# A change to a kernel

A Trainium2 kernel in raw Bass. Each change is traced through the code before it is run; then its result is given, and at the end why.

## The inputs

From the reference program:

~~~python
kernel_name = 'mk_adaln_d1_jaxref_r8_a32c88'
~~~

The reference program's inputs, by name, type and shape:

~~~text
L0_attn_hidden_states: float32 [4, 512, 512]
L0_attn_Wq: float32 [4096, 512]
L0_attn_Wkr: float32 [512, 512]
L0_attn_Wdk: float32 [512, 512]
L0_attn_Wupk: float32 [512, 512]
L0_attn_Wupv: float32 [1024, 512]
L0_attn_Wo: float32 [512, 4096]
L0_ffn_router_weight: float32 [64, 512]
L0_ffn_router_bias: float32 [64]
L0_ffn_expert_bias: float32 [64, 512]
L0_c: float32 [4, 512]
L0_wmod: float32 [512, 3072]
~~~

## The kernel

This version passes the check below. Parts that the changes do not touch are left out, as marked.

~~~python
from contextlib import ExitStack
import numpy as np
import concourse.bass as bass
from concourse import mybir
F32 = mybir.dt.float32
F32R = mybir.dt.float32r
ALU = mybir.AluOpType
ACT = mybir.ActivationFunctionType
P = 128
BATCH, SEQ, HID = 4, 512, 512
HEADS, KV, HD = 32, 8, 128
GROUP = HEADS // KV
LOW = 64
ROPE_HALF = 32
EXPERTS = 64
CH = HID // P
QT = SEQ // P
TILES = BATCH * QT
UNITS = KV * BATCH
ALL = UNITS * GROUP
# ... lines 21 to 25 left out
CAUSAL = P * QT * (QT + 1) // 2
SCALE = 1.0 / float(np.sqrt(np.float32(HD)))
EPS = 1e-5
# ... lines 29 to 33 left out
FIRST_CHUNKS = ["wk", "wq0", "wv", "wq1", "wq2", "wq3"]
FIRST = len(FIRST_CHUNKS)
SUB = 32
SUBS = P // SUB
BY_PE = ALL - 1
PAIRS = (ALL - 2) // 2
UPPER, LOWER = (2, 3), (0, 1)
TILE_ORDER = UPPER + LOWER
FFN_FROM = (AGAIN - SHARED + 1) * GROUP + 4
FFN_EVERY = 2
EXPERT_STEPS = [6, 12, 18, 26]
# ... lines 45 to 51 stand in the diff
MOD_PIECES = [0, 1, 2, 5, 3, 4]
GATE1_ROW, SHIFT2_ROW, SCALE2_ROW, GATE2_ROW, GATED_SHIFT_ROW, GATED_SCALE_ROW = range(6)
# ... lines 54 to 81 left out
def build(nc, A, out):
    ctx = ExitStack()
    with ctx:
        F_RING, W_RING = 5, 4
        base = (nc.sbuf_base + 63) // 64 * 64
        class Region:
            def __init__(self, start):
                self.at = start
            def take(self, name, shape, dt=F32):
                t = nc.alloc_sbuf_tensor_at(name, shape, dt, offset=self.at)
                self.at += (4 * int(np.prod(shape[1:])) + 31) // 32 * 32
                return t
# ... lines 94 to 103 left out
        hi_start = whole.at
# ... lines 105 to 120 left out
        OT = [whole.take(f"OT_{p}", [P, SEQ], F32R) for p in ("hi", "lo")]
# ... lines 122 to 142 left out
        small = [whole.take(f"small{i}", [P, 11]) for i in range(F_RING)]
# ... lines 144 to 147 left out
        hT_bytes = 4 * CH * SEQ
        after0 = Region(lo_start)
        router = after0.take("router", [P, CH, EXPERTS])
        logit, rest = ([after0.take(f"{n}{i}", [P, EXPERTS]) for i in range(W_RING)] for n in ("logit", "rest"))
# ... lines 152 to 173 left out
        assert after2.at <= lo_start + 3 * hT_bytes
        for tiles in (gate1, shift2, scale2):
            tiles.append(tiles[0])
        x_end = [gate1[1], shift2[1], scale2[1], Region(fourth[0]).take("x_end3", [P, HID])]
        x_in = stage[0]
        h2T_end = [Region(probs_at + 4 * HID * i).take(f"h2T_end{i}", [P, HID]) for i in range(2)]
        h2T_end += [Region(blocks_at + 4 * HID * i).take(f"h2T_end{2 + i}", [P, HID]) for i in range(2)]
        normal_end = [gate1[2], shift2[2], scale2[2], normal]
        under_h = [Region(at + SHARED * hT_bytes) for at in (hi_start, lo_start)]
        PT_late_raw = under_h[0].take("PT_late_raw", [P, CAUSAL])
# ... lines 184 to 189 stand in the diff
        wup_in = [Region(early.at).take("wup_in0", [P, CH, 2 * KVC])]
        wup_lo = [early.take("wup_lo0", [P, CH, 2 * KVC], F32R)]
        wup_in.append(Region(early.at).take("wup_in1", [P, CH, 2 * KVC]))
# ... lines 193 to 195 left out
        wdk_in = Region(early.at).take("wdk_in", [P, CH, HID])
        wdk = [wdk_hi, early.take("wdk_lo", [P, CH, HID], F32R)]
        assert early.at <= blocks_at
        modrow = Region(probs_at).take("modrow", [BATCH, 2, HID])
        under_blocks = Region(blocks_at)
# ... lines 201 to 219 left out
        bank = {n: ctx.enter_context(nc.psum_tensor(f"bank_{n}", [P, 512], F32))
# ... lines 221 to 235 left out
        LAST_UNIT = UNITS - 1
        def q_bank(t):
            return bank["pv" if t < 3 else "s3"]
        def kv_bank(u):
            return bank["o3" if u == 0 else "s2"]
        def heads_out(t):
            return [w[:] for w in (OT_late if moved(t) else OT_end)]
        def place_of(t):
            return slice(t % 2 * CAUSAL, (t % 2 + 1) * CAUSAL)
# ... lines 245 to 257 stand in the diff
            if moved(t):
                return ap.rearrange("p (i q a) -> p i q a", i=SUBS, a=SUB)[:, :, tiles[0]:tiles[-1] + 1]
            return ap[:, tiles[0] * P:(tiles[-1] + 1) * P]
        def last_in_order(ap, t, tiles):
            if moved(t):
                return ap.rearrange("p (q i a) -> p i q a", i=SUBS, a=SUB)[:, :, tiles[0]:tiles[-1] + 1]
            return ap[:, tiles[0] * P:(tiles[-1] + 1) * P]
        def pair_queries(ap):
            return ap.rearrange("p (i q a) -> p i q a", q=2, a=SUB)
        def pair_in_order(ap):
            return ap.rearrange("p (q i a) -> p i q a", q=2, a=SUB)
# ... lines 269 to 285 left out
        def sem(name):
            return ctx.enter_context(nc.semaphore(name))
# ... lines 288 to 303 left out
        d_out = [sem(f"d_out{i}") for i in range(F_RING)]
# ... lines 305 to 311 left out
        dve_tp, pool_t = sem("dve_tp"), sem("pool_t")
        dve_t = sem("dve_t")
# ... lines 314 to 316 left out
        dve_s, dve_ri, dve_r, dve_o = (sem("dve_s"), sem("dve_ri"),
                                                      sem("dve_r"), sem("dve_o"))
        pool_a, pool_q = sem("pool_a"), sem("pool_q")
        pe_t, act_e, dve_e = sem("pe_t"), sem("act_e"), sem("dve_e")
        pe_v, pe_k, pe_op = sem("pe_v"), sem("pe_k"), sem("pe_op")
        act_v, act_k = sem("act_v"), sem("act_k")
# ... lines 323 to 332 stand in the diff
            return QT * (t + 1) - qt
# ... lines 334 to 352 left out
        def ffn_tile(t):
            n, rest = divmod(t - FFN_FROM, FFN_EVERY)
# ... lines 355 to 357 left out
        def tensor_program(pe):
# ... lines 359 to 439 left out
            def scores(t, tiles, before=None, now=None):
# ... lines 441 to 449 left out
                for qt in tiles:
# ... lines 451 to 454 left out
                    if qt == 2 and before is not None:
                        tile_waits((bias, before - 2), last=EARLY_TILES - 1)
                    if qt == 1 and before is not None:
                        tile_waits((h2T_copy, before - 1), last=EARLY_TILES - 1)
                    if qt == 1 and now is not None:
                        tile_waits((wT_copy, now - 4), last=EARLY_TILES - 1)
# ... lines 461 to 464 left out
            def transpose_part(t, n):
                name, keys = T_PARTS[n]
# ... lines 467 to 472 stand in the diff
                            pe.wait_ge(act_norm, 2 * t + 2)
                        o = KEY_OFFSET[kb] - start + (qt - kb) * P
                        mm = pe.transpose(bank[name][:, o:o + P], row(t, qt)[:, kb * P:(kb + 1) * P], ident[:])
                mm.then_inc(pe_t, 1)
            def values_pair(p, tiles):
                t = 2 * p
# ... lines 479 to 491 stand in the diff
                    at = KEY_OFFSET[kb] // SUBS + (first - kb) * SUB
                    size = (last_key + 1 - first) * SUB
                    for n, (a, w) in enumerate(passes(v, PT)):
                        ps = w[:].rearrange("p (i k) -> p i k", i=2 * SUBS)[:, :, at:at + size]
# ... lines 496 to 502 stand in the diff
                for h in heads:
# ... lines 504 to 510 stand in the diff
                        o_at = (2 * (j - tiles[0]) + h % 2) * P
                        for n, (o, w) in enumerate(passes(OT_of(p, tiles), wo)):
                            mm = pe.matmul(bank[f"o{j}"][:], o[:, o_at:o_at + P], w[:, h, :],
                                           start=(h == 0 and n == 0), stop=(h == GROUP - 1 and n == 2))
                    if heads[1] == GROUP - 1:
                        mm.then_inc(pe_op, 1)
                    elif j == UPPER[-1]:
# ... lines 518 to 524 stand in the diff
                for kb in range(last_key + 1):
                    first = max(kb, tiles[0])
                    for n, (a, w) in enumerate(passes(v, parts_of(t))):
                        if moved(t):
                            to = last_bank(t)[:].rearrange("p (i k) -> p i k", i=SUBS)[:, :, first * SUB:
                                                                                       (last_key + 1) * SUB]
                            at = KEY_OFFSET[kb] // SUBS + (first - kb) * SUB
                            ps = w[:].rearrange("p (i k) -> p i k", i=SUBS)[:, :, at:at + (last_key + 1 - first) * SUB]
                        else:
                            at = KEY_OFFSET[kb] + (first - kb) * P
                            to = last_bank(t)[:, first * P:(last_key + 1) * P]
# ... lines 536 to 538 left out
            def out_last(t, j):
                h = t % GROUP
                pe.wait_ge(dve_o, head_done(t, LOWER if j in LOWER else UPPER))
                wait_weights(LAST_UNIT, f"wo{h}")
                for n, (o, w) in enumerate(passes(heads_out(t), wo)):
                    mm = pe.matmul(bank[f"o{j}"][:], o[:, j * P:(j + 1) * P], w[:, h, :],
                                   start=False, stop=(t == ALL - 2 and n == 2))
                if t == ALL - 2:
                    mm.then_inc(pe_op, 1)
            def ffn_transpose(i, ps):
                if 0 <= i < TILES:
                    pe.wait_ge(normed, i + 1)
                    for c in range(CH):
                        mm = pe.transpose(bank[ps][:, c * P:(c + 1) * P], normal_of(i)[:, c * P:(c + 1) * P], ident[:])
                    mm.then_inc(transposed, 1)
            def ffn_logits(i, ps):
                if 0 <= i < TILES:
                    pe.wait_ge(h2T_copy, i + 1)
                    pe.wait_ge(d_router, 32)
                    for c in range(CH):
                        mm = pe.matmul(bank[ps][:, 0:EXPERTS], h2T(i)[:, c * P:(c + 1) * P], router[:, c, :],
                                       start=(c == 0), stop=(c == CH - 1))
                    mm.then_inc(logits_done, 1)
            def ffn_weights_T(i, ps):
                if 0 <= i < TILES:
                    pe.wait_ge(w_lo, i + 1)
                    pe.transpose(bank[ps][:, 0:P], weight[i % W_RING][:].bitcast(F32), ident[:]).then_inc(wT, 1)
            def ffn_rows(i, ps):
                pe.wait_ge(h2T_copy, i + 1)
                pe.wait_ge(diagonals, 1)
                pe.wait_ge(dve_y, added(LAST_UNIT, i - EARLY_TILES))
                for c in range(CH):
                    at = slice(c * P, (c + 1) * P)
                    pe.matmul(bank[ps][:, at], h2T(i)[:, at], diagonal[:, c, :], start=(c == 0), stop=False)
            def ffn_mix(i, ps):
                if 0 <= i < TILES:
                    pe.wait_ge(wT_copy, i + 1)
                    if i % QT == 0:
                        pe.wait_ge(e_lo, i // QT + 1)
                    hi, lo = experts[i // QT % 2]
                    pe.matmul(bank[ps][:], weightT[i % W_RING][:], lo[:], start=(i < EARLY_TILES), stop=False)
                    pe.matmul(bank[ps][:], weightT[i % W_RING][:], hi[:], start=False, stop=True).then_inc(mix_done, 1)
            def tile_waits(*pairs, last=TILES - 1):
                for s, i in pairs:
                    if i >= 0:
                        pe.wait_ge(s, min(i, last) + 1)
# ... lines 585 to 663 left out
            pe.wait_ge(act_comb, COMBINED)
# ... lines 665 to 711 stand in the diff
                act.wait_ge(d_wdk, 16)
# ... lines 713 to 719 left out
            def combine(i):
# ... lines 721 to 723 left out
                act.activation(wc_out[i % 4][:], bank[COMBINE_BANKS[i]][:, 0:2 * KVC], ACT.Copy).then_inc(act_comb, 1)
# ... lines 725 to 742 left out
            def split_first(i):
                hi, _ = chunk_target(FIRST_CHUNKS[i])
                act.wait_ge(d_w[i % 2], first_landed(i))
                act.activation(hi, stage[i % 2][:], ACT.Copy).then_inc(act_w, 1)
            def split_chunk(g, i):
                name = CHUNKS[i]
                hi, _ = chunk_target(name)
# ... lines 750 to 774 left out
            def exponentials(t, half):
                m = t % 2
                for qt in HALVES[half]:
                    act.wait_ge(dve_s, score_read(t, qt))
                    ins = act.activation(row(t, qt), row(t, qt), ACT.Exp, bias=row_min[m][:, qt:qt + 1], scale=-1.0,
                                         accum_out=row_sum[m][:, qt:qt + 1])
                ins.then_inc(act_exp, 1)
            def normalise(t, half):
                act.wait_ge(dve_ri, 2 * t + half + 1)
# ... lines 784 to 786 left out
            def split_part_hi(n):
                at, size = part_range(n)
                act.wait_ge(pe_t, n + 1)
                act.activation(PT_end[0][:, at:at + size], bank[T_PARTS[n][0]][:, 0:size], ACT.Copy).then_inc(act_e, 1)
            def split_moved_hi(t):
                act.wait_ge(d_tr[t % 2], 16 * SUBS * (t // 2 + 1))
                if 1 < t < ALL - 2:
                    act.wait_ge(pe_pv, t // 2 * 2)
                for half in range(2):
                    at = slice(half * CAUSAL // 2, (half + 1) * CAUSAL // 2)
# ... lines 797 to 808 stand in the diff
                act.activation(last_in_order(heads_out(t)[0], t, tiles), last_queries(last_bank(t)[:], t, tiles),
                               ACT.Copy).then_inc(act_o, 1)
            def ffn_normal(i):
                if 0 <= i < TILES:
                    s = small[i % F_RING]
# ... lines 814 to 819 stand in the diff
                    else:
                        act.wait_ge(pe_qp, GROUP * last_unit(SHARED - 1) + GROUP)
                    act.activation(normal_of(i)[:], y[:, i, :], ACT.Identity, bias=s[:, 2:3], scale=s[:, 3:4]).then_inc(
                        normed, 1)
            def ffn_modulate(i, ps):
                if 0 <= i < TILES:
                    b = i // QT
                    act.wait_ge(transposed, i + 1)
                    act.wait_ge(d_modT, 48)
                    if 0 < i < EARLY_TILES:
                        act.wait_ge(logits_done, i)
                    if i == EARLY_TILES + 2:
                        act.wait_ge(d_tw[(ALL - 2) % 2], 16 * (ALL // 2))
                    for c in range(CH):
                        at = slice(c * P, (c + 1) * P)
                        ins = act.activation(h2T(i)[:, at], bank[ps][:, at], ACT.Identity,
                                             bias=modT_rows[:, 0, b, c:c + 1], scale=modT_rows[:, 1, b, c:c + 1])
                    ins.then_inc(h2T_copy, 1)
            def make_diagonal():
# ... lines 839 to 842 left out
                ins.then_inc(diagonals, 1)
            def ffn_exp(i):
                if 0 <= i < TILES:
                    s, w = small[i % F_RING], i % W_RING
                    act.wait_ge(bias, i + 1)
                    act.activation(logit[w][:], logit[w][:], ACT.Exp, bias=s[:, 4:5], scale=-1.0, accum_out=s[:, 6:7]).then_inc(
                        exp_done, 1)
            def ffn_weights_copy(i, ps):
                if 0 <= i < TILES:
                    act.wait_ge(wT, i + 1)
                    if i >= W_RING:
                        act.wait_ge(mix_done, i - W_RING + 1)
                    act.activation(weightT[i % W_RING][:], bank[ps][:, 0:P], ACT.Copy).then_inc(wT_copy, 1)
            def split_experts(b):
                act.wait_ge(folded, b + 1)
                act.activation(experts[b % 2][0][:], experts_in[b % 2][:], ACT.Copy).then_inc(e_hi, 1)
            def step(t):
# ... lines 860 to 866 stand in the diff
                if h % 2 == 0 and 0 < t < ALL - 2:
# ... lines 868 to 871 left out
                if n is not None:
                    ffn_exp(early(n - 3))
                exponentials(t + 1, 0)
                if h == 1:
                    v_split_hi(u)
# ... lines 877 to 882 stand in the diff
                normalise(t + 1, 1)
# ... lines 884 to 890 left out
                if n is not None:
                    ffn_modulate(early(n - 1), "s1")
# ... lines 893 to 959 left out
                act.wait_ge(s, 16 * (COMBINED // 4))
# ... lines 961 to 991 stand in the diff
                dve.wait_ge(pe_mod, j + 1)
# ... lines 993 to 997 left out
                elif j == 1:
                    dve.tensor_scalar(where, ps[0:BATCH, :], 1.0, None, ALU.add).then_inc(dve_mod, 1)
                elif j in (2, 3):
                    if j == 3:
                        dve.wait_ge(dve_mod, MOD_DONE[2])
                    dve.tensor_scalar(gate_a[:], ps[0:BATCH, :], 0.0, 2.0, ALU.is_ge, ALU.mult).then_inc(dve_mod, 1)
                    dve.wait_ge(dve_mod, MOD_READ[j] - 1)
                    dve.scalar_tensor_tensor(out=gate_b[:], in0=gate_a[:], scalar=-1.0, in1=ps[0:BATCH, :],
                                             op0=ALU.add, op1=ALU.mult).then_inc(dve_mod, 1)
# ... lines 1007 to 1081 left out
            def v_split_lo(u):
                dve.wait_ge(act_v, u + 1)
                hi, lo = v_parts
# ... lines 1085 to 1095 left out
            def invert_sums(t, half):
                m = t % 2
                dve.wait_ge(act_exp, 2 * t + half + 1)
                dve.reciprocal(row_inv[m][:, half_cols(half)], row_sum[m][:, half_cols(half)]).then_inc(dve_ri, 1)
            def split_part_lo(n):
                at, size = part_range(n)
                dve.wait_ge(act_e, n + 1)
                dve.tensor_tensor(PT_end[1][:, at:at + size], bank[T_PARTS[n][0]][:, 0:size],
                                  PT_end[0][:, at:at + size].bitcast(F32), ALU.subtract).then_inc(dve_e, 1)
            def transpose_blocks(t, tiles=QUERY_ORDER):
# ... lines 1106 to 1108 left out
                for qt in tiles:
                    if qt == 1:
                        dve.wait_ge(act_norm, 2 * t + 2)
                    keys = row(t, qt).rearrange("p (k j b) -> p k j b", j=SUBS, b=SUB)
                    whole_keys = min(qt + 1, 3)
                    ins = dve.transpose(blocks_v[:, qt:qt + 3 * whole_keys - 2:3], keys[:, 0:whole_keys])
                    if qt == 3:
# ... lines 1116 to 1123 stand in the diff
                    dve.tensor_tensor(lo[:, at], raw_of(t)[:, at], hi[:, at].bitcast(F32), ALU.subtract).then_inc(dve_t, 1)
# ... lines 1125 to 1131 stand in the diff
                dve.wait_ge(act_o, head_done(t, tiles))
                dve.tensor_tensor(last_in_order(lo, t, tiles), last_queries(last_bank(t)[:], t, tiles),
                                  last_in_order(hi.bitcast(F32), t, tiles), ALU.subtract).then_inc(dve_o, 1)
            def add_out(u, tiles=range(QT)):
                for j in tiles:
                    ps = bank[f"o{j}"]
                    i = place(u)[1] * QT + j
                    dve.wait_ge(pe_op, added(u, j) - 1)
                    dve.tensor_tensor(y[:, i, :], ps[:], y[:, i, :], ALU.add).then_inc(dve_y, 1)
            def gate_out(j):
                dve.wait_ge(pe_op, QT * LAST_UNIT + j + 1)
                dve.wait_ge(residual, j + 1)
                dve.tensor_tensor(x_end[j][:], bank[f"o{j}"][:], gate1[BATCH - 1][:], ALU.mult).then_inc(dve_y, 1)
            def ffn_x1(i):
                if 0 <= i < TILES:
                    if i < EARLY_TILES:
                        dve.wait_ge(gated, i + 1)
                        dve.wait_ge(d_xin, 16 * (i + 1))
                        add = x_in
                    else:
                        dve.wait_ge(dve_y, added(LAST_UNIT, i - EARLY_TILES))
                        add = x_end[i - EARLY_TILES]
# ... lines 1154 to 1163 left out
            def ffn_bias(i, ps):
                if 0 <= i < TILES:
                    s, w = small[i % F_RING], i % W_RING
                    dve.wait_ge(logits_done, i + 1)
                    if i >= W_RING:
                        dve.wait_ge(chosen, i - W_RING + 1)
                    dve.wait_ge(d_router, 32)
                    dve.tensor_tensor_reduce(logit[w][:], bank[ps][:, 0:EXPERTS], router_bias[:], -1.0, -LOWEST,
                                             ALU.add, ALU.min, s[:, 4:5]).then_inc(bias, 1)
# ... lines 1173 to 1185 left out
            def ffn_choose(i):
                if 0 <= i < TILES:
                    w = i % W_RING
                    dve.wait_ge(replaced, i + 1)
                    dve.tensor_tensor(rest[w][:], logit[w][:], rest[w][:], ALU.subtract).then_inc(chosen, 1)
            def ffn_weigh(i):
                if 0 <= i < TILES:
                    s, w = small[i % F_RING], i % W_RING
                    dve.wait_ge(chosen, i + 1)
                    dve.tensor_scalar(rest[w][:], rest[w][:], s[:, 7:8], 0.0, ALU.mult, ALU.add,
                                      accum_out=s[:, 8:9]).then_inc(weighed, 1)
# ... lines 1197 to 1201 left out
            def top_end(i):
                s, w = small[i % F_RING], i % W_RING
                dve.wait_ge(exp_done, i + 1)
# ... lines 1205 to 1224 stand in the diff
                    dve.wait_ge(shifted, i + 1)
                    dve.wait_ge(weighed, i + 1)
                    dve.scalar_tensor_tensor(out=h2[m][:], in0=h2[m][:], scalar=small[m][:, 8:9], in1=y[:, i, :],
                                             op0=ALU.mult, op1=ALU.add).then_inc(kept, 1)
            def finish(i, ps):
                if 0 <= i < TILES:
                    m = i % F_RING
                    dve.wait_ge(mix_done, i + 1)
                    dve.wait_ge(kept, i + 1)
                    dve.tensor_tensor(h2[m][:], bank[ps][:], h2[m][:], ALU.add).then_inc(mixed, 1)
            def step(t):
# ... lines 1236 to 1253 stand in the diff
                invert_sums(t + 1, 0)
                if h == 1:
                    v_split_lo(u)
# ... lines 1257 to 1262 stand in the diff
                    k_rope(u + 1)
                if h == 3 and u + 1 < UNITS:
                    transpose_values(u + 1)
                if n is not None:
                    finish(early(n - 4), "s1")
                    ffn_top(early(n - 3))
                    ffn_bias(early(n - 2), "s2")
                    keep(early(n - 3))
                if h % 2 == 1:
                    transpose_blocks(t + 1, QUERY_ORDER[2:])
# ... lines 1273 to 1279 stand in the diff
            dve.reciprocal(c_exp[:], c_exp[:]).then_inc(dve_pro, 1)
            dve.wait_ge(dve_pro, 2)
            dve.tensor_tensor(c_silu[:], c_in[:], c_exp[:], ALU.mult).then_inc(dve_pro, 1)
# ... lines 1283 to 1336 left out
            dve.wait_ge(act_comb, COMBINED)
            transpose_blocks(0)
# ... lines 1339 to 1375 stand in the diff
        def pool_program(pool):
            def statistics(b):
# ... lines 1378 to 1380 left out
                pool.tensor_scalar(ve[:, s], mean_var[:, s, 1], EPS, None, ALU.add).then_inc(pool_ln, 1)
                pool.wait_ge(pool_ln, 2 * b + 1)
                pool.tensor_tensor(rstd[:, s], ve[:, s], power[:, s], ALU.pow).then_inc(pool_ln, 1)
            def split_h(n):
                pool.wait_ge(act_h, n + 1)
                pool.tensor_tensor(hT[1][:, n, :], h_raw[n % 2][:], hT[0][:, n, :].bitcast(F32),
                                   ALU.subtract).then_inc(pool_h, 1)
            def split_piece(name, slot, event):
                hi, lo = chunk_target(name)
                pool.wait_ge(act_w, event + 1)
                pool.tensor_tensor(lo, stage[slot][:], hi.bitcast(F32), ALU.subtract).then_inc(pool_w, 1)
            def q_rope(t):
                pool.wait_ge(dve_r, t + 1)
                pool.tensor_tensor(rot_c[:], rot_c[:], rot_s[:], ALU.add).then_inc(pool_a, 1)
            def q_split(t):
                hi, lo = qT[t % 2]
# ... lines 1397 to 1403 stand in the diff
                    pool.tensor_tensor(lo[:, at], raw_of(t)[:, at], hi[:, at].bitcast(F32),
                                       ALU.subtract).then_inc(pool_t, 1)
            def k_rope(u):
                pool.wait_ge(dve_kr, u + 1)
                pool.tensor_tensor(kv_raw[:], kv_raw[:], kv_rot[:], ALU.add).then_inc(pool_ka, 1)
            def k_split(u):
                pool.wait_ge(act_k, u + 1)
                pool.tensor_tensor(kT[1][:], kv_raw[:], kT[0][:].bitcast(F32), ALU.subtract).then_inc(pool_k, 1)
# ... lines 1412 to 1416 left out
            def ffn_gate(i):
                b, j = i // QT, i % QT
                if 0 <= i < EARLY_TILES:
                    pool.wait_ge(d_rows[b], 48)
                    pool.wait_ge(dve_y, added(last_unit(b), j))
                    pool.tensor_tensor(y[:, i, :], y[:, i, :], gate1[b][:], ALU.mult).then_inc(gated, 1)
            def add_x(j):
                i = EARLY_TILES + j
                pool.wait_ge(d_rows[BATCH - 1], 16)
                pool.wait_ge(dve_y, added(LAST_UNIT - 1, j))
                pool.tensor_tensor(y[:, i, :], y[:, i, :], gate1[BATCH - 1][:], ALU.mult).then_inc(gated, 1)
                pool.wait_ge(gated, i + 1)
                pool.wait_ge(d_xend, 16 * QT)
                pool.tensor_tensor(y[:, i, :], y[:, i, :], x_end[j][:], ALU.add).then_inc(residual, 1)
            def split_experts(b):
                pool.wait_ge(e_hi, b + 1)
                hi, lo = experts[b % 2]
                pool.tensor_tensor(lo[:], experts_in[b % 2][:], hi[:].bitcast(F32), ALU.subtract).then_inc(e_lo, 1)
# ... lines 1435 to 1442 stand in the diff
                pool.wait_ge(d_experts, 48 * (b + 1))
                pool.tensor_tensor(experts_in[b % 2][:], experts_in[b % 2][:], gate2[b % 2][:], ALU.mult).then_inc(folded, 1)
            def ffn_offset(i):
                if 0 <= i < TILES:
                    s = small[i % F_RING]
                    pool.wait_ge(root, i + 1)
                    pool.tensor_scalar(s[:, 2:3], s[:, 0:1], s[:, 3:4], -1.0, ALU.mult, ALU.mult).then_inc(offset, 1)
            def scale_rows(i):
                if 0 <= i < TILES:
                    m = i % F_RING
                    pool.wait_ge(normed, i + 1)
# ... lines 1454 to 1456 left out
                    if i >= F_RING:
                        pool.wait_ge(d_out[m], 16 * (i // F_RING))
                    pool.tensor_tensor(h2[m][:], normal_of(i)[:], scale2[i // QT][:], ALU.mult).then_inc(scaled, 1)
# ... lines 1460 to 1556 left out
        def sync_program(sp):
# ... lines 1558 to 1570 left out
            def load_piece(g, name, slot):
                to = stage[slot]
# ... lines 1573 to 1613 left out
            def store_blocks(t):
                sp.wait_ge(dve_tp, t + 1)
                if t >= 2:
                    sp.wait_ge(d_tr[t % 2], 16 * SUBS * (t // 2))
                sp.dma_start(blocks_d[t % 2], blocks[:]).then_inc(d_tw[t % 2], 16)
            def store_values(u):
                sp.wait_ge(dve_vt, u + 1)
                if u >= 2:
                    sp.wait_ge(d_vr[u % 2], 16 * SUBS * (u // 2))
                sp.dma_start(vblocks_d[u % 2], kv_raw[:]).then_inc(d_vw[u % 2], 16)
            def load_values(u):
                sp.wait_ge(d_vw[u % 2], 16 * (u // 2 + 1))
                rows = vblocks_d[u % 2].rearrange("(i b) (j x) -> j b i x", b=SUB, j=SUBS)
                for j in range(SUBS):
                    to = kv_raw[j * SUB:(j + 1) * SUB, :].rearrange("p (i x) -> p i x", i=SUBS)
                    sp.dma_start(to, rows[j]).then_inc(d_vr[u % 2], 16)
            def load_transposed(t):
# ... lines 1631 to 1636 stand in the diff
                for j in range(SUBS):
                    to = raw_of(t)[j * SUB:(j + 1) * SUB, :].rearrange("p (i x) -> p i x", i=SUBS)
                    sp.dma_start(to, rows[j]).then_inc(d_tr[t % 2], 16)
            def load_row(b, n):
                if b < SHARED:
                    sp.wait_ge(pe_qp, GROUP * last_unit(b) + GROUP)
                else:
                    sp.wait_ge(shifted, QT)
                to, row = ((gate1, GATE1_ROW), (shift2, GATED_SHIFT_ROW), (scale2, GATED_SCALE_ROW))[n]
                sp.dma_start(to[b][:], mod_d[row, b:b + 1, :].broadcast_to([P, HID])).then_inc(d_rows[b], 16)
# ... lines 1647 to 1717 left out
            load_chunk(0, 0)
            load_chunk(0, 1)
# ... lines 1720 to 1726 stand in the diff
                if t % GROUP == 0 and t > 0:
                    load_values(t // GROUP)
# ... lines 1729 to 1735 left out
                late = [(name, u) for name, u in again(t) if u == LAST_UNIT and name.startswith("wo")]
                for name, u in again(t):
                    if (name, u) not in late:
                        load_split(name, u)
# ... lines 1740 to 1745 stand in the diff
                    load_split(name, w)
# ... lines 1747 to 1749 left out
                if before is not None and before + 1 < EARLY_TILES:
# ... lines 1751 to 1818 left out
~~~

## The check

Each version is built for the chip and then run in the instruction-level simulator with its race detector on. The run must end, and the outputs must be finite and agree with the reference within bounds. A version can fail by a data race, a semaphore race, a deadlock, NaN or inf, wrong values, a read of memory that it has not written, or a refusal by the build. The simulator fills memory that was never written with NaN and refuses most reads of bytes that still belong to an earlier tile.

## Change 1, to the kernel above

~~~diff
--- before.py
+++ after.py
@@ -45,7 +45,7 @@
 EARLY_TILES = SHARED * QT
 KEY_ORDER = [0, 1, 3, 2]
 KEY_OFFSET = {0: 0, 1: 512, 3: 896, 2: 1024}
-T_PARTS = [("s3", [0]), ("s2", [1, 3]), ("s1", [2])]
+T_PARTS = [("s3", [0]), ("s2", [1, 3]), ("pv", [2])]
 QUERY_ORDER = [3, 2, 1, 0]
 COMBINED = KV // 2 * CH
 COMBINE_BANKS = ["s3", "s2"] * (COMBINED // 2 - 1) + ["s3", "o1"]
@@ -184,6 +184,7 @@
         PT_late.insert(0, under_h[1].take("PT_late_hi", [P, CAUSAL], F32R))
         OT_upper = [r.take(f"OT_upper_{p}", [P, SEQ], F32R) for r, p in zip(under_h, ("hi", "lo"))]
         assert under_h[0].at <= hi_start + BATCH * hT_bytes
+        PT_first_raw = Region(hi_start + 2 * hT_bytes).take("PT_first_raw", [P, CAUSAL])
         diagonal = Region(stage_at).take("diagonal", [P, CH, P])
         early = Region(wo_at)
         wup_hi = early.take("wup_hi", [P, CH, 2 * KVC], F32R)
@@ -245,13 +246,17 @@
         def parts_of(t):
             return [w[:, place_of(t)] for w in PT] if t < ALL - 2 else [w[:] for w in (PT_late if moved(t) else PT_end)]
         def raw_of(t):
+            if t == 2 * PAIRS - 2:
+                return PT_first_raw[:]
             return PT_raw[:, place_of(t)] if t < ALL - 2 else PT_late_raw[:]
         def pair_done(p, tiles):
             return 2 * p + (1 if (tiles == UPPER) == (p < PAIRS - 1) else 2)
         def head_done(t, tiles):
             return 2 * PAIRS + (0 if tiles == LOWER else 2) + (1 if t == ALL - 1 else 2)
         def OT_of(p, tiles):
-            return OT_upper if p == PAIRS - 1 and tiles == UPPER else OT
+            return OT_upper if (p, tiles) in ((PAIRS - 2, LOWER), (PAIRS - 1, UPPER)) else OT
+        def pair_bank(p, tiles):
+            return bank["s1" if (p, tiles) == (PAIRS - 1, UPPER) else "pv"]
         def last_bank(t):
             return bank["s2" if moved(t) else "s3"]
         def last_queries(ap, t, tiles):
@@ -323,10 +328,10 @@
         dve_vt, dve_v, dve_kr, dve_y = sem("dve_vt"), sem("dve_v"), sem("dve_kr"), sem("dve_y")
         pool_ka, pool_k = sem("pool_ka"), sem("pool_k")
         act_w, pool_w = sem("act_w"), sem("pool_w")
-        (gated, residual, folded, kept, diagonals, inverted, x1, stat, aggregated, with_eps, root, offset, normed, scaled, shifted, transposed,
+        (gated, residual, folded, kept, diagonals, inverted, weight_sum, x1, stat, aggregated, with_eps, root, offset, normed, scaled, shifted, transposed,
          h2T_copy, logits_done, bias, exp_done, top_done, replaced, chosen, weighed, wT, wT_copy, mix_done,
          mixed, e_hi, e_lo, w_hi, w_lo) = (sem(f"f_{n}") for n in (
-             "gated", "residual", "folded", "kept", "diagonals", "inverted", "x1", "stat", "aggregated", "with_eps", "root", "offset", "normed",
+             "gated", "residual", "folded", "kept", "diagonals", "inverted", "weight_sum", "x1", "stat", "aggregated", "with_eps", "root", "offset", "normed",
              "scaled", "shifted", "transposed", "h2T", "logits", "bias", "exp", "top", "replaced", "chosen",
              "weighed", "wT", "wT_copy", "mix", "mixed", "e_hi", "e_lo", "w_hi", "w_lo"))
         def score_read(t, qt):
@@ -467,6 +472,8 @@
                 start = KEY_OFFSET[keys[0]]
                 if n == 0:
                     pe.wait_ge(act_norm, 2 * t + 1)
+                if name == "pv":
+                    pe.wait_ge(dve_o, pair_done(PAIRS - 1, LOWER))
                 for kb in keys:
                     for qt in reversed(range(kb, QT)):
                         if n == 0 and qt == 1:
@@ -479,13 +486,15 @@
                 if p < PAIRS - 1:
                     pe.wait_ge(pool_t, 2 * (t + 1) + 2)
                 else:
-                    pe.wait_ge(dve_t, 2)
-                    pe.wait_ge(pool_t, 2 * (t + 1))
+                    pe.wait_ge(dve_t, 3)
+                    pe.wait_ge(pool_t, 2 * t + 1)
                 if t % GROUP == 0:
                     pe.wait_ge(dve_v, t // GROUP + 1)
-                if pair_done(p, tiles) > 1:
+                if p == PAIRS - 1 and tiles == UPPER:
+                    pe.wait_ge(dve_s, score_read(ALL - 1, 0))
+                elif pair_done(p, tiles) > 1:
                     pe.wait_ge(dve_o, pair_done(p, tiles) - 1)
-                to = bank["pv"][:].rearrange("p (i k) -> p i k", i=2 * SUBS)
+                to = pair_bank(p, tiles)[:].rearrange("p (i k) -> p i k", i=2 * SUBS)
                 last_key = tiles[-1]
                 for kb in range(last_key + 1):
                     first = max(kb, tiles[0])
@@ -496,7 +505,7 @@
                         mm = pe.matmul(to[:, :, (first - tiles[0]) * SUB:], a[:, kb, :], ps,
                                        start=(kb == 0 and n == 0), stop=(kb == last_key and n == 2))
                 mm.then_inc(pe_pv, 1)
-            def out_pair(p, tiles):
+            def out_pair(p, tiles, some=None):
                 u = 2 * p // GROUP
                 heads = [2 * p % GROUP, 2 * p % GROUP + 1]
                 pe.wait_ge(dve_o, pair_done(p, tiles))
@@ -504,7 +513,7 @@
                     wait_weights(u, f"wo{h}")
                 if p == 0:
                     pe.wait_ge(dve_vt, 1)
-                for j in tiles:
+                for j in some or tiles:
                     if heads[0] == 0 and u > 0:
                         pe.wait_ge(dve_y, added(u - 1, j))
                     for h in heads:
@@ -518,7 +527,7 @@
                         mm.then_inc(pe_upper, 1)
             def values_last(t, tiles):
                 if moved(t):
-                    pe.wait_ge(pool_t, 2 * t)
+                    pe.wait_ge(pool_t, 2 * t - 1)
                 else:
                     pe.wait_ge(dve_e, len(T_PARTS))
                 last_key = tiles[-1]
@@ -665,47 +674,47 @@
             pe.wait_ge(pool_h, BATCH * CH)
             for t in range(BY_PE):
                 step(t)
+            values_pair(PAIRS - 1, UPPER)
             for n in range(len(T_PARTS)):
                 transpose_part(BY_PE, n)
-            values_pair(PAIRS - 1, UPPER)
             out_pair(PAIRS - 1, LOWER)
             values_last(ALL - 1, LOWER)
             values_last(ALL - 2, LOWER)
-            out_pair(PAIRS - 1, UPPER)
-            for j in LOWER:
-                out_last(ALL - 1, j)
-                out_last(ALL - 2, j)
+            for t in (ALL - 1, ALL - 2):
+                for j in LOWER:
+                    out_last(t, j)
             values_last(ALL - 1, UPPER)
             values_last(ALL - 2, UPPER)
             a, b, c, d = range(EARLY_TILES, TILES)
             ffn_transpose(a, "pv")
+            out_pair(PAIRS - 1, UPPER, [2])
             out_last(ALL - 1, 2)
             out_last(ALL - 2, 2)
             ffn_logits(a, "s1")
-            ffn_rows(a, "o0")
+            out_pair(PAIRS - 1, UPPER, [3])
+            ffn_transpose(b, "s3")
             out_last(ALL - 1, 3)
             out_last(ALL - 2, 3)
-            ffn_transpose(b, "s3")
             ffn_logits(b, "s2")
-            ffn_rows(b, "o1")
             ffn_transpose(c, "pv")
             tile_waits((bias, a))
-            ffn_logits(c, "s1")
+            ffn_weights_T(a, "s1")
+            ffn_rows(a, "o0")
+            ffn_mix(a, "o0")
+            ffn_logits(c, "s3")
+            tile_waits((bias, b))
+            ffn_transpose(d, "s2")
+            ffn_rows(b, "o1")
+            ffn_weights_T(b, "pv")
+            ffn_mix(b, "o1")
             ffn_rows(c, "o2")
-            ffn_transpose(d, "s3")
-            tile_waits((h2T_copy, c))
-            ffn_weights_T(a, "pv")
-            ffn_mix(a, "o0")
-            tile_waits((bias, b))
-            ffn_logits(d, "s2")
+            ffn_logits(d, "s1")
             ffn_rows(d, "o3")
-            ffn_weights_T(b, "s3")
-            ffn_mix(b, "o1")
             tile_waits((bias, c))
-            ffn_weights_T(c, "s1")
+            ffn_weights_T(c, "s3")
             ffn_mix(c, "o2")
             tile_waits((bias, d))
-            ffn_weights_T(d, "s2")
+            ffn_weights_T(d, "s1")
             ffn_mix(d, "o3")
         def scalar_program(act):
             def split_down():
@@ -797,12 +806,12 @@
                     act.activation(parts_of(t)[0][:, at], raw_of(t)[:, at], ACT.Copy).then_inc(act_t, 1)
             def pair_split_hi(p, tiles):
                 act.wait_ge(pe_pv, pair_done(p, tiles))
-                if tiles == LOWER and p < PAIRS - 1:
+                if tiles == LOWER and p < PAIRS - 2:
                     if p % 2 == 0:
                         act.wait_ge(pe_upper, p // 2 + 1)
                     else:
                         act.wait_ge(pe_op, QT * (p // 2) + 2)
-                act.activation(pair_in_order(OT_of(p, tiles)[0][:]), pair_queries(bank["pv"][:]),
+                act.activation(pair_in_order(OT_of(p, tiles)[0][:]), pair_queries(pair_bank(p, tiles)[:]),
                                ACT.Copy).then_inc(act_o, 1)
             def last_split_hi(t, tiles):
                 act.wait_ge(pe_pv, head_done(t, tiles))
@@ -814,6 +823,7 @@
                     act.wait_ge(offset, i + 1)
                     if i >= EARLY_TILES:
                         act.wait_ge(shifted, EARLY_TILES)
+                        act.wait_ge(dve_t, 2)
                     elif i > 0:
                         act.wait_ge(scaled, i)
                         act.wait_ge(transposed, i)
@@ -860,7 +870,7 @@
                 u, h, n, before = t // GROUP, t % GROUP, ffn_tile(t), ffn_tile(t - 1)
                 if h % 2 == 1 and t > 1:
                     pair_split_hi(t // 2 - 1, UPPER)
-                if h % 2 == 0 and t > 2:
+                if h % 2 == 0 and 2 < t < ALL - 2:
                     pair_split_hi(t // 2 - 2, LOWER)
                 if h % 2 == 1 and t + 2 < ALL:
                     q_split(t + 2)
@@ -877,6 +887,8 @@
                 exponentials(t + 1, 1)
                 if n is not None:
                     ffn_normal(early(n - 1))
+                if t == ALL - 3:
+                    pair_split_hi(PAIRS - 2, LOWER)
                 normalise(t + 1, 0)
                 if h == 2 and u + 1 < UNITS:
                     k_split(u + 1)
@@ -961,31 +973,31 @@
             for t in range(BY_PE):
                 step(t)
             pair_split_hi(PAIRS - 1, LOWER)
+            pair_split_hi(PAIRS - 1, UPPER)
             for n in range(len(T_PARTS)):
                 split_part_hi(n)
             split_moved_hi(ALL - 2)
-            pair_split_hi(PAIRS - 1, UPPER)
             last_split_hi(ALL - 1, LOWER)
             last_split_hi(ALL - 2, LOWER)
+            last_split_hi(ALL - 1, UPPER)
+            last_split_hi(ALL - 2, UPPER)
             a, b, c, d = range(EARLY_TILES, TILES)
-            last_split_hi(ALL - 1, UPPER)
             ffn_normal(a)
-            last_split_hi(ALL - 2, UPPER)
             ffn_modulate(a, "pv")
             ffn_normal(b)
+            ffn_exp(a)
             ffn_modulate(b, "s3")
             ffn_normal(c)
+            ffn_weights_copy(a, "s1")
             ffn_modulate(c, "pv")
-            ffn_exp(a)
             ffn_normal(d)
             ffn_exp(b)
-            ffn_modulate(d, "s3")
-            ffn_weights_copy(a, "pv")
+            ffn_modulate(d, "s2")
+            ffn_weights_copy(b, "pv")
             ffn_exp(c)
-            ffn_weights_copy(b, "s3")
-            ffn_weights_copy(c, "s1")
+            ffn_weights_copy(c, "s3")
             ffn_exp(d)
-            ffn_weights_copy(d, "s2")
+            ffn_weights_copy(d, "s1")
         def vector_program(dve):
             def keep_modulation(j):
                 ps = bank["o0" if j % 2 == 0 else "o1"]
@@ -1116,8 +1128,8 @@
                         dve.transpose(blocks_v[:, KEY_OFFSET[3] // P], keys[:, 3])
                 if tiles[-1] == QUERY_ORDER[-1]:
                     ins.then_inc(dve_tp, 1)
-            def split_moved_lo(t):
-                for half in range(2):
+            def split_moved_lo(t, halves=(0, 1)):
+                for half in halves:
                     at = slice(half * CAUSAL // 2, (half + 1) * CAUSAL // 2)
                     dve.wait_ge(act_t, 2 * t + half + 1)
                     hi, lo = parts_of(t)
@@ -1125,7 +1137,7 @@
             def pair_split_lo(p, tiles):
                 dve.wait_ge(act_o, pair_done(p, tiles))
                 hi, lo = OT_of(p, tiles)
-                dve.tensor_tensor(pair_in_order(lo[:]), pair_queries(bank["pv"][:]), pair_in_order(hi[:].bitcast(F32)),
+                dve.tensor_tensor(pair_in_order(lo[:]), pair_queries(pair_bank(p, tiles)[:]), pair_in_order(hi[:].bitcast(F32)),
                                   ALU.subtract).then_inc(dve_o, 1)
             def last_split_lo(t, tiles):
                 hi, lo = heads_out(t)
@@ -1205,20 +1217,18 @@
                 dve.max(top8[i % F_RING][:], logit[w][:]).then_inc(top_done, 1)
                 ffn_replace(i)
                 dve.wait_ge(replaced, i + 1)
-                dve.tensor_tensor(rest[w][:], logit[w][:], rest[w][:], ALU.subtract).then_inc(chosen, 1)
-                dve.wait_ge(chosen, i + 1)
-                dve.tensor_scalar(rest[w][:], rest[w][:], 1.0, 0.0, ALU.mult, ALU.add, accum_out=s[:, 7:8]).then_inc(
-                    weighed, 1)
+                dve.scalar_tensor_tensor(out=rest[w][:], in0=rest[w][:], scalar=-1.0, in1=logit[w][:], op0=ALU.mult,
+                                         op1=ALU.add, accum_out=s[:, 7:8]).then_inc(weighed, 1)
                 dve.wait_ge(weighed, i + 1)
                 dve.wait_ge(wT, i - W_RING + 1)
                 dve.reciprocal(s[:, 9:11], s[:, 6:8]).then_inc(inverted, 1)
                 dve.wait_ge(inverted, i - EARLY_TILES + 1)
                 dve.tensor_scalar(weight[w][:, 0:EXPERTS], rest[w][:], s[:, 10:11], None, ALU.mult).then_inc(w_hi, 1)
-                dve.tensor_tensor(s[:, 8:9], s[:, 7:8], s[:, 9:10], ALU.mult)
                 dve.wait_ge(w_hi, i + 1)
                 dve.scalar_tensor_tensor(out=weight[w][:, EXPERTS:], in0=rest[w][:], scalar=s[:, 10:11],
                                          in1=weight[w][:, 0:EXPERTS].bitcast(F32), op0=ALU.mult,
                                          op1=ALU.subtract).then_inc(w_lo, 1)
+                dve.tensor_tensor(s[:, 8:9], s[:, 7:8], s[:, 9:10], ALU.mult).then_inc(weight_sum, 1)
             def keep(i):
                 if 0 <= i < TILES:
                     m = i % F_RING
@@ -1236,18 +1246,17 @@
                 u, h, n, before = t // GROUP, t % GROUP, ffn_tile(t), ffn_tile(t - 1)
                 if h % 2 == 1 and t > 1:
                     pair_split_lo(t // 2 - 1, UPPER)
-                if t == ALL - 2:
-                    pair_split_lo(t // 2 - 2, LOWER)
                 mask_and_max(t + 1, 0)
                 if t == ALL - 2:
                     split_moved_lo(t - 2)
+                    split_moved_lo(t - 1, [1])
                 elif h % 2 == 0 and t > 2:
                     pair_split_lo(t // 2 - 2, LOWER)
                 mask_and_max(t + 1, 1)
                 if before is not None:
                     ffn_x1(early(before))
                     ffn_stats(early(before))
-                if h == 2 and u > 0:
+                if h == 2 and 0 < u < LAST_UNIT:
                     add_out(u - 1, UPPER)
                 if h == 3 and u > 0:
                     add_out(u - 1, LOWER)
@@ -1257,6 +1266,8 @@
                 if t + 3 < ALL:
                     q_rope(t + 3)
                 invert_sums(t + 1, 1)
+                if t == ALL - 3:
+                    pair_split_lo(PAIRS - 2, LOWER)
                 if h % 2 == 1:
                     transpose_blocks(t + 1, QUERY_ORDER[:2])
                 if h == 1 and u + 1 < UNITS:
@@ -1273,7 +1284,7 @@
                 elif moved(t + 1):
                     transpose_blocks(t + 1)
                 if t == ALL - 2:
-                    add_out(u - 1, LOWER)
+                    add_out(u - 1, TILE_ORDER)
             dve.wait_ge(act_pro, 1)
             dve.tensor_scalar(c_exp[:], c_exp[:], 1.0, None, ALU.add).then_inc(dve_pro, 1)
             dve.wait_ge(dve_pro, 1)
@@ -1339,37 +1350,41 @@
             for t in range(BY_PE):
                 step(t)
             pair_split_lo(PAIRS - 1, LOWER)
+            pair_split_lo(PAIRS - 1, UPPER)
             for n in range(len(T_PARTS)):
                 split_part_lo(n)
-            pair_split_lo(PAIRS - 1, UPPER)
             last_split_lo(ALL - 1, LOWER)
             last_split_lo(ALL - 2, LOWER)
             def begin(i):
                 gate_out(i - EARLY_TILES)
                 ffn_x1(i)
                 ffn_stats(i)
+                s = small[i % F_RING]
+                dve.wait_ge(aggregated, i + 1)
+                dve.tensor_scalar(s[:, 2:3], s[:, 1:2], EPS, None, ALU.add).then_inc(with_eps, 1)
             def finish_end(i, ps):
                 m = i % F_RING
                 dve.wait_ge(mix_done, i + 1)
+                dve.wait_ge(weight_sum, i - EARLY_TILES + 1)
                 dve.wait_ge(d_out[m], 16 * (i // F_RING))
                 dve.scalar_tensor_tensor(out=h2[m][:], in0=bank[ps][:], scalar=small[m][:, 8:9], in1=y[:, i, :],
                                          op0=ALU.mult, op1=ALU.add).then_inc(mixed, 1)
             a, b, c, d = range(EARLY_TILES, TILES)
             begin(a)
-            begin(b)
             last_split_lo(ALL - 1, UPPER)
             last_split_lo(ALL - 2, UPPER)
+            begin(b)
             begin(c)
+            ffn_bias(a, "s1")
+            top_end(a)
             begin(d)
-            ffn_bias(a, "s1")
             ffn_bias(b, "s2")
-            top_end(a)
             top_end(b)
-            ffn_bias(c, "s1")
+            ffn_bias(c, "s3")
             finish_end(a, "o0")
             top_end(c)
-            ffn_bias(d, "s2")
             finish_end(b, "o1")
+            ffn_bias(d, "s1")
             top_end(d)
             finish_end(c, "o2")
             finish_end(d, "o3")
@@ -1397,7 +1412,7 @@
                 pool.wait_ge(act_q, t + 1)
                 pool.tensor_tensor(lo[:], rot_c[:], hi[:].bitcast(F32), ALU.subtract).then_inc(pool_q, 1)
             def split_moved_lo(t):
-                for half in range(2):
+                for half in range(1 if t == 2 * PAIRS - 1 else 2):
                     at = slice(half * CAUSAL // 2, (half + 1) * CAUSAL // 2)
                     pool.wait_ge(act_t, 2 * t + half + 1)
                     hi, lo = parts_of(t)
@@ -1435,8 +1450,9 @@
             def ffn_stats(i):
                 if 0 <= i < TILES:
                     m = i % F_RING
-                    pool.wait_ge(aggregated, i + 1)
-                    pool.tensor_scalar(small[m][:, 2:3], small[m][:, 1:2], EPS, None, ALU.add).then_inc(with_eps, 1)
+                    if i < EARLY_TILES:
+                        pool.wait_ge(aggregated, i + 1)
+                        pool.tensor_scalar(small[m][:, 2:3], small[m][:, 1:2], EPS, None, ALU.add).then_inc(with_eps, 1)
                     pool.wait_ge(with_eps, i + 1)
                     pool.tensor_tensor(small[m][:, 3:4], small[m][:, 2:3], minus_half[:], ALU.pow).then_inc(root, 1)
             def fold_experts(b):
@@ -1631,6 +1647,8 @@
                 sp.wait_ge(d_tw[t % 2], 16 * (t // 2 + 1))
                 if t == ALL - 2:
                     sp.wait_ge(pe_qp, ALL)
+                elif t == 2 * PAIRS - 2:
+                    sp.wait_ge(shifted, EARLY_TILES)
                 elif t > 1:
                     sp.wait_ge(pe_pv, t // 2 * 2)
                 rows = blocks_d[t % 2].rearrange("(i b) (j x) -> j b i x", b=SUB, j=SUBS)
@@ -1720,7 +1738,8 @@
             store_blocks(0)
             for t in range(ALL):
                 if t % 2 == 1 and moved(t):
-                    load_transposed(t - 1)
+                    if t < ALL - 3:
+                        load_transposed(t - 1)
                     load_transposed(t)
                 if t == ALL - 2:
                     load_transposed(t)
@@ -1740,6 +1759,8 @@
                 u, h = t // GROUP, t % GROUP
                 if h == 3 and u + 1 < UNITS:
                     store_values(u + 1)
+                if t == ALL - 4:
+                    load_transposed(t)
                 if moved(t + 1):
                     store_blocks(t + 1)
                 for name, w in late:
~~~

### Trace

1. Hunks in order.
- `T_PARTS[2]` moves from bank s1 to pv.
- `PT_first_raw`, 5120 bytes at `hi_start + 2 * hT_bytes`.
- `raw_of(124)` returns it (PAIRS = 63, ALL = 128); `OT_of` gives OT_upper also to (61, LOWER); `pair_bank` gives s1 to (62, UPPER).
- New semaphore `weight_sum`.
- `transpose_part`: pv waits dve_o.
- `values_pair`: counts dve_t 3, pool_t 249; UPPER of 62 waits dve_s.
- `out_pair` takes `some`; `values_last` waits pool_t 251.
- PE tail reordered, with new banks.
- ACT: guard of `pair_split_hi`, `ffn_normal` waits dve_t 2, step 125 takes (61, LOWER), tail reordered.
- DVE: `split_moved_lo` halves, `top_end` fused, step 126 changes, `add_out` moved, `begin` makes with_eps, tail reordered.
- Pool: half of head 125 dropped, with_eps only for early tiles.
- SP: load of 124 moved to t = 124, waiting shifted 12.

2. Split counts. DVE in step 126 runs `split_moved_lo(t - 2)` (head 124, dve_t 1, 2) and `split_moved_lo(t - 1, [1])` (head 125, second half, dve_t 3). The old wait `pe.wait_ge(pool_t, 2 * (t + 1))` was 250, which is heads 0..123 and 125, so Pool already skipped 124. Pool now does `range(1 if t == 2 * PAIRS - 1 else 2)`: 248 + 1 = 249, matching `2 * t + 1` at t = 124. Head 126 brings 251 = 2 * 126 - 1. No half of head 125 is left unsplit, and none is done twice.

3. Does DVE's wait for act_t 252 sit before something ACT needs first? DVE waits it between `mask_and_max(127, 0)` and `mask_and_max(127, 1)`; ACT's `exponentials(127, 1)` needs the latter. If ACT split head 125 after that, a cycle would form. ACT's splits of 124 and 125 stand in lines left out (868 to 871 or 884 to 890). The split of 124 had to come before `exponentials(127, 1)` already, because DVE waited act_t 250 at the same spot. The printed lines show no cycle; the place of 125 stays unseen.

4. PT_first_raw: who owned the bytes? They lie in batch 2's hT, and possibly in tiles placed there afterwards (lines 152 to 173 left out). The load waits `sp.wait_ge(shifted, EARLY_TILES)`, so all twelve early tiles have read their scale and shift rows. Afterwards ACT writes `normal_end`, made of gate1[2], shift2[2], scale2[2] and normal. `act.wait_ge(dve_t, 2)` holds ACT until DVE has read both halves of raw 124, and ACT's own reads precede act_t 249 and 250. 5120 bytes fit within 8192. The load fills it by `rows[j]`, four DMAs into d_tr[0], before `split_moved_hi(124)` waits 16 * 4 * 63.

5. SP order: store_blocks(124) is issued at the end of t = 123, then `if t == ALL - 4: load_transposed(t)` at 124; at t = 125 the `t < ALL - 3` guard drops the second load of 124, and 125 loads as before. Head 124 is loaded once. Nothing printed makes shifted 12 depend on a later SP entry.

6. OT_upper written earlier. It lies under batch 3's hT, read by query projections up to pe_qp 128. ACT writes it in step 125 after `q_split(127)` of the same step; the lo follows in DVE after act_o 124. `q_split(127)` needs Pool's rotated sum, and Pool's `pool.wait_ge(dve_r, t + 1)` follows DVE `q_rope(127)` of step 124, which consumes that projection. So the last hT read precedes. Then (62, UPPER) overwrites OT_upper after pe_pv 126; `out_pair(61, LOWER)` belongs to the step loop, ahead of `values_pair(62, UPPER)`, and the Trainium skill's TensorE page says matmuls complete in program order.

7. Step 125 cycle? ACT waits pe_pv 124 after `exponentials(126, 1)`; DVE reaches `pair_split_lo(61, LOWER)` after `invert_sums(126, 1)`, whose act_exp 254 ACT has already issued. PE's values for it need dve_o 123 (start of DVE step 125) and pool_t 248. PE's step is left out, but none of the printed waits returns to ACT's later work.

8. PSUM after the loop. (62, UPPER) enters s1 after `score_read(127, 0)` = 512, the last score read. Part 2 enters pv after dve_o 125, the DVE read of (62, LOWER), which itself follows ACT's. `values_last(127, LOWER)` waits dve_e 3 before reusing s3, and s2 follows. UPPER values wait behind `out_last(126, ·)`, dve_o 128, so LOWER reads of those banks are over. act_o order 125, 126, 127, 128, 129, 130 agrees on PE, ACT and DVE.

9. Outputs. `out_pair(62, UPPER, [2])` opens o2 (h = 0, start) before `out_last(127, 2)`; [3] likewise. Both wait `dve_y, added(30, j)`, from `add_out(u - 1, TILE_ORDER)`, order 2, 3, 0, 1 as UPPER then LOWER before. The removed step-126 UPPER addition is thus replaced once, not lost. pe_op rises for j = 0, 1, 2, 3, as `gate_out` counts.

10. FFN tail by hand, a..d = 12..15.
- transpose(a) pv: normed 13 comes from `begin(a)`, which needs j = 0 only. logits(a) s1: dve_o 126 was waited.
- transpose(b) s3: dve_o 129 waited by `out_last(127, 2)`. logits(b) s2: dve_o 130 waited.
- logits(b) needs h2T_copy 14, behind ACT `ffn_exp(a)`, which needs bias 13; DVE does `begin(c)` first, pe_op j = 2 already issued. Not circular.
- transpose(c) pv: h2T_copy 13. weights_T(a) s1: bias 13. logits(c) s3: h2T_copy 14. transpose(d) s2: bias 14. weights_T(b) pv: h2T_copy 15.
- logits(d) s1: wT_copy 13 was waited by mix(a). weights_T(c) s3: bias 15; weights_T(d) s1: bias 16.
- mix(b) needs wT_copy 14, behind modulate(d), whose transpose has been issued. `ffn_rows` precedes `ffn_mix` in each o bank. DVE's `finish_end(b)` before `ffn_bias(d)` needs mix 14, issued before logits(d). Every bank hand-over has its wait.

11. with_eps now has two incrementers. Can DVE's thirteenth meet a Pool wait for 12 or less? DVE reaches `begin(a)` after consuming early tiles' logits, which depend on Pool's root for all twelve. The increments are ordered, and column 2 of the ring slot has been consumed. Pool waits with_eps 13 before `pow`. No mixing.

12. `top_end`: `rest * -1 + logit` equals the old difference; accum_out is the sum under op1 add, as the two-step form gave. Legality of accum_out on `scalar_tensor_tensor`: the Trainium skill does not say; operands are fp32 SBUF. `chosen` stops at 12; `ffn_bias(15)` needs 12, so nothing starves. s[:, 8:9] moved last, and `finish_end` waits weight_sum 1..4; its inputs follow `inverted`.

13. Weighing: no printed fault. Remaining risks are ACT's unseen place for head 125's split (deadlock), unseen tenants of PT_first_raw, and the fused accumulator (values or refusal). The riskiest access is the DMA into PT_first_raw, closed by `sp.wait_ge(shifted, EARLY_TILES)` and `act.wait_ge(dve_t, 2)`. The forecast is that the version will pass.

Verdict before the run: it passes the check (chance of passing: 75 in 100).

### Result

The version passed the check. It also gave the right result on a Trainium2 chip.

## Why change 1 passed

A near version failed with a data race:

~~~text
RaceCondition: Single-core race (core 0)
READ(small0_102) without proper synchronization with prior op WRITE(small0_102) which is DVE instruction #3398, but this READ is only synchronized with DVE instructions through #3397.
Prior Instruction I-20401 : DVE TensorTensor out=[dt.float32@small0_102_set+8:[[11, 128], [1, 1]]] in=[dt.float32@small0_102_set+7:[[11, 128], [1, 1]], dt.float32@small0_102_set+9:[[11, 128], [1, 1]]] op=AluOpType.mult 
[cut]
~~~

From that version to this one:

~~~diff
--- before.py
+++ after.py
@@ -329,8 +329,8 @@
         pool_ka, pool_k = sem("pool_ka"), sem("pool_k")
         act_w, pool_w = sem("act_w"), sem("pool_w")
-        (gated, residual, folded, kept, diagonals, inverted, x1, stat, aggregated, with_eps, root, offset, normed, scaled, shifted, transposed,
+        (gated, residual, folded, kept, diagonals, inverted, weight_sum, x1, stat, aggregated, with_eps, root, offset, normed, scaled, shifted, transposed,
          h2T_copy, logits_done, bias, exp_done, top_done, replaced, chosen, weighed, wT, wT_copy, mix_done,
          mixed, e_hi, e_lo, w_hi, w_lo) = (sem(f"f_{n}") for n in (
-             "gated", "residual", "folded", "kept", "diagonals", "inverted", "x1", "stat", "aggregated", "with_eps", "root", "offset", "normed",
+             "gated", "residual", "folded", "kept", "diagonals", "inverted", "weight_sum", "x1", "stat", "aggregated", "with_eps", "root", "offset", "normed",
              "scaled", "shifted", "transposed", "h2T", "logits", "bias", "exp", "top", "replaced", "chosen",
              "weighed", "wT", "wT_copy", "mix", "mixed", "e_hi", "e_lo", "w_hi", "w_lo"))
@@ -1229,5 +1229,5 @@
                                          in1=weight[w][:, 0:EXPERTS].bitcast(F32), op0=ALU.mult,
                                          op1=ALU.subtract).then_inc(w_lo, 1)
-                dve.tensor_tensor(s[:, 8:9], s[:, 7:8], s[:, 9:10], ALU.mult)
+                dve.tensor_tensor(s[:, 8:9], s[:, 7:8], s[:, 9:10], ALU.mult).then_inc(weight_sum, 1)
             def keep(i):
                 if 0 <= i < TILES:
@@ -1366,4 +1366,5 @@
                 m = i % F_RING
                 dve.wait_ge(mix_done, i + 1)
+                dve.wait_ge(weight_sum, i - EARLY_TILES + 1)
                 dve.wait_ge(d_out[m], 16 * (i // F_RING))
                 dve.scalar_tensor_tensor(out=h2[m][:], in0=bank[ps][:], scalar=small[m][:, 8:9], in1=y[:, i, :],
~~~

The easiest place to break was the product `dve.tensor_tensor(s[:, 8:9], s[:, 7:8], s[:, 9:10], ALU.mult)`. `finish_end` reads it as `scalar=small[m][:, 8:9]`.

In the passing kernel the product stood before the `w_lo` instruction. `finish_end` waits for `mix_done`, which follows `wT` and so `w_lo`. DVE was therefore known finished through an instruction after the product.

The change moves the product behind `w_lo`, so that chain ends one instruction too early. The new `.then_inc(weight_sum, 1)` and `dve.wait_ge(weight_sum, i - EARLY_TILES + 1)` restore the order.

The near version lacks both. Its message names the write to column 8 of `small0_102` as DVE #3398, with the READ synchronized only "through #3397". #3397 is likely the `w_lo` instruction. Slot 0 fits tile 15 (15 % 5 = 0), so the reader is likely `finish_end(d, "o3")`. For tiles 12 to 14, DVE waits on later results of its own in a following `top_end` before the read; after `top_end(d)` nothing of that kind comes.

The rule is in the message: a read needs synchronization with its producer. The code adds that `finish_end` reads on the producer's own engine, which the cut message does not show. The VectorE page agrees that DRAIN does not make a same-engine read-after-write safe, though it reports one intervening DVE op removing the measured staleness. The near version on a chip: not run.

The trace in hindsight. Step 12 decided it: "s[:, 8:9] moved last, and `finish_end` waits weight_sum 1..4". That is the pair whose absence the near run reports, though the step does not say that the move lost the cover of `w_lo`, and step 13 ranks `PT_first_raw` riskier. Recounted: pool_t 249 and 251, dve_t 3, act_t 252, dve_o 125 to 130, 5120 bytes.

Step 3 rested on the unseen place of head 125's ACT split, step 4 on unseen tenants of `PT_first_raw`, step 6 on the step loop's `out_pair(61, LOWER)`, and step 7 on PE's unseen step. The result settles the feared deadlock and race for this build, and that the fused `accum_out` is accepted and gives values within bounds. The chip's right result was its own run.

To carry over. When an instruction without an increment is moved behind the one whose semaphore its reader depends on, check that the reader, even on the same engine, still waits on something at or after its new place. The last tile of a loop needs its own check, since later waits may cover only the earlier ones.
